# A change to a kernel

A Trainium2 kernel in raw Bass. Each change is traced through the code before it is run; then its result is given, and at the end why.

## The inputs

From the reference program:

~~~python
kernel_name = 'mk_lm_tower_d1_tok_ids768_r4_b79e98'
~~~

The reference program's inputs, by name, type and shape:

~~~text
x: int32 [2, 1024]
L0_tok_link_ids: int32 [8]
L0_tok_wte: float32 [50257, 192]
L0_tok_gamma: float32 [192]
L0_tok_beta: float32 [192]
L0_tok_W_proj: float32 [512, 192]
L0_tok_W_val: float32 [512, 192]
L0_tok_W_out: float32 [192, 512]
L0_tok_value_traces: float32 [8, 64, 64]
L0_attn_W_qkv: float32 [192, 576]
L0_attn_b_qkv: float32 [576]
L0_attn_W_proj: float32 [192, 192]
L0_attn_b_proj: float32 [192]
L0_attn_W_gp: float32 [192, 49]
L0_attn_alpha: float32 []
L0_ffn_phi: float32 [64, 16, 192]
L0_ffn_ln_g: float32 [64, 192]
L0_ffn_ln_b: float32 [64, 192]
L0_ffn_w1: float32 [64, 192, 384]
L0_ffn_b1: float32 [64, 384]
L0_ffn_w2: float32 [64, 384, 192]
L0_ffn_b2: float32 [64, 192]
~~~

## The kernel

This version passes the check below. Parts that the changes do not touch are left out, as marked.

~~~python
from contextlib import ExitStack
import concourse.bass as bass
from concourse import mybir
F32 = mybir.dt.float32
F32R = mybir.dt.float32r
I32 = mybir.dt.int32
ALU = mybir.AluOpType
ACT = mybir.ActivationFunctionType
AX = mybir.AxisListType.X
P = 128
def build(nc, a, out):
    NB, S = a["x"].shape
    D = a["L0_tok_wte"].shape[1]
    HD = a["L0_tok_W_proj"].shape[0]
    HEADS, DT, _ = a["L0_tok_value_traces"].shape
    G = a["L0_attn_W_gp"].shape[1]
    NE, NP, _ = a["L0_ffn_phi"].shape
    HID = a["L0_ffn_w1"].shape[2]
    NL = a["L0_tok_link_ids"].shape[0]
    DB = D - P
    Q = 64
    KT = S // P
    NT = NB * KT
    C = S // Q
    SLOTS = C + 1
    HP = HD // P
    PC = P + 3 * DB + 2
    CB1, CB2 = P, P + 2 * DB
    W2N = D + G + 1
    NS = NE * NP
    ST = NS // P
    EPT = P // NP
    GE = 4
    NG = NE // GE
    DH = D // 2
    HC = HID // P
    SCALE = float(D) ** -0.5
    TRACE_LR, TRACE_DECAY, ERASE_LR = 0.1, 0.99, 1.0
# ... lines 39 to 42 left out
    moe_in = ExitStack()
    def sb(name, shape, dt=F32, where=None):
        return (where or ctx).enter_context(nc.sbuf_tensor(name, shape, dt))
    def sem(name):
        return ctx.enter_context(nc.semaphore(name))
    with ctx:
        ident = sb("ident", [P, P])
        res = sb("res", [P, NT, D])
# ... lines 51 to 53 left out
        lnT = sb("lnT", [DH, 4, NE])
        st6 = sb("st6", [P, NT, 6])
        mv = sb("mv", [P, NT, 2])
        ve = sb("ve", [P, NT])
        rstd = sb("rstd", [P, NT])
        nmr = sb("nmr", [P, NT])
        mhalf = sb("mhalf", [P, 32])
# ... lines 61 to 97 left out
        XH = sb("XH", [P, 2, NB * SLOTS * Q], F32R, front)
        XL = sb("XL", [P, 2, NB * SLOTS * Q], F32R, front)
# ... lines 100 to 154 left out
        ec = sb("ec", [P, NT, NS])
        rsC = sb("rsC", [P, NT])
        riC = sb("riC", [P, NT])
        nmC = sb("nmC", [P, NT])
        nmD = sb("nmD", [P, NB * ST])
        csD = sb("csD", [P, NB * ST])
        ciD = sb("ciD", [P, NB * ST])
        xsT = sb("xsT", [DH + 1, 2, NE, NB, NP])
        xs = sb("xs", [P, 2, D])
# ... lines 164 to 166 left out
        ls = sb("ls", [P, KT, NS], where=moe_in)
        dt_ = sb("dt_", [P, S], where=moe_in)
        ds = sb("ds", [P, KT, P], where=moe_in)
        x2 = sb("x2", [P, NT, D], where=moe_in)
        x2t = sb("x2t", [P, 2, P + 2 * DB], where=moe_in)
        X2H = sb("X2H", [P, 2, 2, P], F32R, moe_in)
        X2L = sb("X2L", [P, 2, 2, P], F32R, moe_in)
        moe_in.close()
        RING = 3
# ... lines 176 to 184 left out
        ys_dram = nc.dram_tensor("ys_dram", [NG, P, D], F32, kind="Internal").ap()
        ps = ctx.enter_context(nc.psum_tensor("ps", [P, 8, 512], F32))
        def bank(k, n=1):
            return ps[:, k:k + n, :].rearrange("p k c -> p (k c)")
        names = """in_ids in_tok in_mix in_attn in_phi barrier
# ... lines 190 to 200 left out
            f_stats f_rstd  x2t_ready x2T_filled x2h_ready x2l_ready l_filled  lmax_ready c_exp
            dT_filled dmax_ready d_exp d_filled d_copied_a d_copied_v xs_filled xs_sum xs_scaled xs_stats xs_rstd xs_norm xsT_filled
            xsT_ready xsT_ones
# ... lines 204 to 210 left out
        ENGINES = 5
        def meet(eng, n):
            eng.drain().then_inc(m["barrier"], 1)
            eng.wait_ge(m["barrier"], ENGINES * n)
        block = ctx.enter_context(nc.Block())
        SETUP = ["wpA", "wpB1", "wpB2", "wqT", "wkT", "wvT3", "kA", "kB1", "kB2", "vA", "vB1", "vB2",
                 "wvA", "wvB", "woA", "woB", "bpA", "bpB", "nA", "nB1", "nB2"]
        at = {n: k for k, n in enumerate(SETUP)}
        def setup_bank(name):
            return bank(6 + at[name] % 2)
        @block.sync
        def _(sp):
# ... lines 223 to 225 left out
            sp.dma_start(ids[P - 1:P, C:C + 2], x_rows[P - 1:P, 0:2]).then_inc(m["in_ids"], 16)
            sp.dma_start(ident[:], a["c_ident"]).then_inc(m["in_ids"], 16)
            sp.dma_start(links[:], a["L0_tok_link_ids"].unsqueeze(0).broadcast_to([P, NL])).then_inc(m["in_tok"], 16)
            sp.dma_start(valid[:], a["c_valid"]).then_inc(m["in_tok"], 16)
            sp.dma_start(gam[:], a["L0_tok_gamma"].unsqueeze(0).broadcast_to([P, D])).then_inc(m["in_tok"], 16)
# ... lines 231 to 289 left out
        def _(pool):
            pc = [0]
            def link(ins):
                pc[0] += 1
                ins.then_inc(m["p_chain"], 1)
                pool.wait_ge(m["p_chain"], pc[0])
            nc.gpsimd.memset(ones[:], 1.0).then_inc(m["ones_ready"], 1)
            link(nc.gpsimd.memset(mhalf[:], -0.5))
            pool.wait_ge(m["idx_ready"], 1)
            for i in range(NB * (KT + 1)):
                nc.gpsimd.indirect_dma_start(
                    tok[:, i, :], None, a["L0_tok_wte"], bass.IndirectOffsetOnAxis(ap=idx[:, i:i + 1], axis=0)
                ).then_inc(gathered[i], 16)
            nc.gpsimd.memset(XL[DB:P, 1, :].bitcast(F32), 1.0).then_inc(m["xl_ones"], 1)
            pool.wait_ge(m["xl_ones"], 1)
            nc.gpsimd.memset(X1L[DB:P, 1, :].bitcast(F32), 1.0).then_inc(m["xl_ones"], 1)
            pool.wait_ge(m["xl_ones"], 2)
            def rsqrt(i, eps):
                link(nc.gpsimd.tensor_scalar(ve[:, i:i + 1], mv[:, i, 1:2], eps, None, ALU.add))
                return nc.gpsimd.tensor_tensor(rstd[:, i:i + 1], ve[:, i:i + 1], mhalf[:, 0:1], ALU.pow)
            def head_factors(i):
                pool.wait_ge(m["q_normed"], i + 1)
                link(nc.gpsimd.tensor_scalar(fac[:, i, :], ss[:, i, :], 1e-16, None, ALU.max))
                link(nc.gpsimd.tensor_tensor(fac[:, i, :], fac[:, i, :], mhalf[:, 0:HEADS], ALU.pow))
                nc.gpsimd.tensor_scalar(fac[:, i, :], fac[:, i, :], mask[:, i:i + 1], None, ALU.mult).then_inc(m["q_fac"], 1)
            pool.wait_ge(m["mask_ready"], 1)
            for s in range(NT + 4):
                if s < NT:
                    pool.wait_ge(m["front_stats"], s + 1)
                    link(rsqrt(s, 1e-5))
                    nc.gpsimd.tensor_scalar(rm[:, s:s + 1], rstd[:, s:s + 1], mask[:, s:s + 1], None,
                                            ALU.mult).then_inc(m["front_rstd"], 1)
                if 3 <= s < NT + 3:
                    head_factors(s - 3)
            def ln_factors(i, eps, done):
                link(rsqrt(i, eps))
                nc.gpsimd.tensor_scalar(nmr[:, i:i + 1], mv[:, i, 0:1], rstd[:, i:i + 1], -1.0,
                                        ALU.mult, ALU.mult).then_inc(done, 1)
            for i in range(NT):
                pool.wait_ge(m["h_stats"], i + 1)
                ln_factors(i, 1e-5, m["h_rstd"])
            meet(pool, 1)
            nc.gpsimd.memset(gw[:], 0.0).then_inc(m["half_ready"], 1)
            pool.wait_ge(m["ph_summed"], 1)
            link(nc.gpsimd.tensor_scalar(prs[:], pss[:], 1e-6, None, ALU.add))
            nc.gpsimd.tensor_tensor(prs[:].rearrange("p c k -> p (c k)"), prs[:].rearrange("p c k -> p (c k)"),
                                    mhalf[:, 0:2 * NP], ALU.pow).then_inc(m["ph_rsqrt"], 1)
            meet(pool, 2)
            nc.gpsimd.memset(xsT[DH:DH + 1, 1, :, :, :], 1.0).then_inc(m["xsT_ones"], 1)
            pool.wait_ge(m["xsT_ones"], 1)
            for b in range(NB):
                for k in range(KT):
                    i = b * KT + k
                    pool.wait_ge(m["f_stats"], i + 1)
                    ln_factors(i, 1e-5, m["f_rstd"])
                for t in range(ST):
                    pool.wait_ge(m["xs_stats"], b * ST + t + 1)
                    ln_factors(b * ST + t, 1e-5, m["xs_rstd"])
            meet(pool, 3)
        @block.tensor
        def _(pe):
            mm = nc.tensor.matmul
            def fill(name):
                k = at[name]
                if k >= 2:
                    pe.wait_ge(m["setup_taken"], k - 1)
                return setup_bank(name)
            def filled(ins):
                ins.then_inc(m["setup_filled"], 1)
            def permute(dst, src, n):
                for b in range(NB):
                    for jj in range(2):
                        last = mm(dst[jj * Q:(jj + 1) * Q, b * n:(b + 1) * n], ident[:, b * Q:(b + 1) * Q],
                                  src[:, jj:2 * n:2], start=True, stop=True)
                return last
            def product(dst, xH, xL, wAh, wAl, wB1, wB2):
                mm(dst, xH(0, P), wAh, start=True, stop=False)
                mm(dst, xH(0, P), wAl, start=False, stop=False)
                mm(dst, xL(0, P), wAh, start=False, stop=False)
                mm(dst, xH(1, P), wB1, start=False, stop=False)
                return mm(dst, xL(1, DB + 2), wB2, start=False, stop=True)
# ... lines 371 to 417 left out
            def slots(b, s):
                lo = (b * SLOTS + s) * Q
                return slice(lo, lo + P)
            gram = bank(4)[:, 0:HP * DT].rearrange("p (t c) -> p t c", t=HP)
            cpr = bank(5)
            def tok_T(i):
                pe.wait_ge(m["xh_ready"], i + 1)
                if i >= 2:
                    pe.wait_ge(m["xl_ready"], i - 1)
                d = bank(i % 2)
                nc.tensor.transpose(d[:, 0:P], xh[:, i % 3, 0:P], ident[:])
                nc.tensor.transpose(d[:, P:2 * P], xh[:, i % 3, P:P + 2 * DB], ident[:]).then_inc(m["xT_filled"], 1)
            def cprime(i):
                b, k = divmod(i, KT)
                nxt = b * (KT + 1) + k + 1
                pe.wait_ge(gathered[nxt], 16)
                mm(cpr[:, 0:D], xm[:, i % 3, 0:P], tok[:, nxt, :], start=(i == 0), stop=False, skip_group_check=True)
                mm(cpr[0:DB + 1, 256:256 + D], xm[:, i % 3, P:D + 1], tok[:, nxt, :], start=False, stop=False,
                   skip_group_check=True).then_inc(m["cprime_done"], 1)
            def q_proj(i):
                b, k = divmod(i, KT)
                pe.wait_ge(m["xl_ready"], i + 1)
                if i >= 2:
                    pe.wait_ge(m["qe_ready"], i - 1)
                c = slots(b, 2 * k + 1)
                product(bank(2 + i % 2), lambda h, n: XH[0:n, h, c], lambda h, n: XL[0:n, h, c],
                        wpAh[:], wpAl[:], wpB1[:], wpB2[:]).then_inc(m["q_filled"], 1)
            def grams(i):
                pe.wait_ge(m["qe_ready"], i + 1)
                for h in range(HEADS):
                    t, r = divmod(h, 2)
                    q = qe[:, i % 2, h * DT:(h + 1) * DT]
                    last = mm(gram[r * DT:(r + 1) * DT, t, :], q, q, start=(i == 0 and t == 0), stop=False,
                              skip_group_check=True)
                last.then_inc(m["gram_done"], 1)
# ... lines 453 to 501 left out
            def x1_T(i):
                pe.wait_ge(m["x1_ready"], i + 1)
                if i >= 2:
                    pe.wait_ge(m["x1l_ready"], i - 1)
                d = bank(3 + i % 2)
                nc.tensor.transpose(d[:, 0:P], x1t[:, i % 3, 0:P], ident[:])
                nc.tensor.transpose(d[:, P:2 * P], x1t[:, i % 3, P:P + 2 * DB], ident[:]).then_inc(m["x1T_filled"], 1)
            def value_proj(i):
                pe.wait_ge(m["x1l_ready"], i + 1)
                if i >= 2:
                    pe.wait_ge(m["pr_taken"], i - 1)
                c = slice(i * P, (i + 1) * P)
                product(bank(5 + i % 2)[:, 0:W2N], lambda h, n: X1H[0:n, h, c], lambda h, n: X1L[0:n, h, c],
                        vAh[:], vAl[:], vB1[:], vB2[:]).then_inc(m["pr_filled"], 1)
# ... lines 516 to 623 left out
            def x2_T(i):
                pe.wait_ge(m["x2t_ready"], i + 1)
                if i >= 2:
                    pe.wait_ge(m["x2l_ready"], i - 1)
                d = bank(6 + i % 2)
                nc.tensor.transpose(d[:, 0:P], x2t[:, i % 2, 0:P], ident[:])
                nc.tensor.transpose(d[:, P:2 * P], x2t[:, i % 2, P:P + 2 * DB], ident[:]).then_inc(m["x2T_filled"], 1)
            def logits(i):
                pe.wait_ge(m["x2l_ready"], i + 1)
                if i >= 2:
                    pe.wait_ge(m["c_exp"], i - 1)
                for hf in range(2):
                    d = bank(2 * (i % 2) + hf)
                    c = slice(hf * 512, (hf + 1) * 512)
                    xHt, xLt = X2H[:, i % 2], X2L[:, i % 2]
                    mm(d, xHt[:, 0, :], phAh[:, c], start=True, stop=False)
                    mm(d, xHt[:, 0, :], phAl[:, c], start=False, stop=False)
                    mm(d, xLt[:, 0, :], phAh[:, c], start=False, stop=False)
                    mm(d, xHt[:, 1, :], phB[:, c], start=False, stop=False)
                    last = mm(d, xLt[0:DB, 1, :], phB[0:DB, c], start=False, stop=True)
                last.then_inc(m["l_filled"], 1)
            def logits_T(j):
                b, t = divmod(j, ST)
                if t >= 2:
                    pe.wait_ge(m["d_exp"], j - 1)
                for k in range(KT):
                    last = nc.tensor.transpose(bank(2 * (t % 2) + k // 4)[:, (k % 4) * P:(k % 4 + 1) * P],
                                               ls[:, k, t * P:(t + 1) * P], ident[:])
                last.then_inc(m["dT_filled"], 1)
            def dispatch_T(j):
                b, t = divmod(j, ST)
                pe.wait_ge(m["d_exp"], j + 1)
                if j >= 1:
                    pe.wait_ge(m["d_copied_a"], j)
                    pe.wait_ge(m["d_copied_v"], j)
                for k in range(KT):
                    last = nc.tensor.transpose(bank(4 + k // 4)[:, (k % 4) * P:(k % 4 + 1) * P],
                                               dt_[:, k * P:(k + 1) * P], ident[:])
                    if k % 4 == 3:
                        last.then_inc(m["d_filled"], 1)
            def dispatch(j):
                b, t = divmod(j, ST)
                if j >= 1:
                    pe.wait_ge(m["xs_scaled"], j)
                for k in range(KT):
                    if k == 0:
                        pe.wait_ge(m["d_copied_a"], j + 1)
                    if k == KT // 2:
                        pe.wait_ge(m["d_copied_v"], j + 1)
                    last = mm(bank(6)[:, 0:D], ds[:, k, :], x2[:, b * KT + k, :], start=(k == 0), stop=(k == KT - 1))
                last.then_inc(m["xs_filled"], 1)
            def xs_T(j):
                pe.wait_ge(m["xs_norm"], j + 1)
                if j >= 1:
                    pe.wait_ge(m["xsT_ready"], j)
                d = bank(7)
                nc.tensor.transpose(d[0:DH, 0:P], xs[:, j % 2, 0:DH], ident[:])
                nc.tensor.transpose(d[0:DH, P:2 * P], xs[:, j % 2, DH:D], ident[:]).then_inc(m["xsT_filled"], 1)
            for b in range(NB):
                if b:
                    pe.wait_ge(m["xsT_ready"], b * ST)
                    pe.wait_ge(m["xs_scaled"], b * ST)
                for s in range(KT + 1):
                    if s < KT:
                        x2_T(b * KT + s)
                    if s >= 1:
                        logits(b * KT + s - 1)
                pe.wait_ge(m["c_exp"], (b + 1) * KT)
                pe.wait_ge(m["lmax_ready"], (b + 1) * KT)
                for s in range(ST + 2):
                    j = b * ST + s
                    if 1 <= s < ST + 1:
                        dispatch_T(j - 1)
                    if s < ST:
                        logits_T(j)
                    if 1 <= s < ST + 1:
                        dispatch(j - 1)
                    if s >= 2:
                        xs_T(j - 2)
            meet(pe, 3)
            def hidden(g):
                r = g % RING
                pe.wait_ge(w_loaded[r], 16 * (3 + GE) * (g // RING + 1))
                if g >= 1:
                    pe.wait_ge(m["hid_gelu"], g)
                for half in range(2):
                    n = DH + half
                    for j in range(GE):
                        last = mm(bank(0)[32 * j:32 * j + 32, 0:HID],
                                  xsT[0:n, half, GE * g + j, :, :].rearrange("d b s -> d (b s)"),
                                  w1r[r][0:n, j, half, :], start=(half == 0), stop=(half == 1),
                                  tile_position=(0, 32 * j))
                last.then_inc(m["hid_filled"], 1)
            def hidden_T(g):
                pe.wait_ge(m["hid_gelu"], g + 1)
                if g >= 1:
                    pe.wait_ge(m["hT_ready"], g)
                for c in range(HC):
                    last = nc.tensor.transpose(bank(1)[:, c * P:(c + 1) * P], hs[:, g % 2, c * P:(c + 1) * P], ident[:])
                last.then_inc(m["hT_filled"], 1)
# ... lines 724 to 751 left out
            LAG = 4
# ... lines 753 to 764 left out
        def _(act):
            sc = nc.scalar
            ac = [0]
            def link(ins):
                ac[0] += 1
                ins.then_inc(m["a_chain"], 1)
                act.wait_ge(m["a_chain"], ac[0])
# ... lines 772 to 830 left out
            def group_weights(i):
                act.wait_ge(m["gw_filled"], i + 1)
                if i >= 1:
                    act.wait_ge(m["z_ready"], i)
                sc.copy(gws[:], bank(2, 2)).then_inc(m["gw_copied"], 1)
            def exps(i):
                act.wait_ge(m["norm_ready"], i + 1)
                sc.activation(zz[:, i % 2, :], zz[:, i % 2, :], ACT.Exp, bias=nmx[:, i:i + 1],
                              accum_out=rsum[:, i:i + 1]).then_inc(m["e_ready"], 1)
            def turn(i):
                act.wait_ge(m["et_filled"], 2 * i + 1)
                if i >= 1:
                    act.wait_ge(m["o_filled"], i)
                sc.copy(et[:, 0:KT // 2, :].rearrange("p k c -> p (k c)"), bank(4)).then_inc(m["et_copied_a"], 1)
            for s in range(NT + 1):
                if s >= 1:
# ... lines 847 to 851 left out
            def x2_tile(i):
                act.wait_ge(m["f_rstd"], i + 1)
                if i >= 2:
                    act.wait_ge(m["x2T_filled"], i - 1)
                sc.activation(x2[:, i, :], res[:, i, :], ACT.Identity, bias=nmr[:, i:i + 1], scale=rstd[:, i:i + 1])
                sc.activation(x2t[:, i % 2, 0:D], res[:, i, :], ACT.Identity, bias=nmr[:, i:i + 1], scale=rstd[:, i:i + 1])
                sc.activation(x2t[:, i % 2, D:D + DB], res[:, i, P:D], ACT.Identity, bias=nmr[:, i:i + 1],
                              scale=rstd[:, i:i + 1]).then_inc(m["x2t_ready"], 1)
            def x2_hi(i):
                act.wait_ge(m["x2T_filled"], i + 1)
                if i >= 2:
                    act.wait_ge(m["l_filled"], i - 1)
                sc.copy(X2H[:, i % 2, :, :], bank(6 + i % 2)[:, 0:2 * P].rearrange("p (h c) -> p h c", h=2)
                        ).then_inc(m["x2h_ready"], 1)
            def c_exps(i):
                act.wait_ge(m["lmax_ready"], i + 1)
                sc.activation(ec[:, i, :], bank(2 * (i % 2), 2), ACT.Exp, bias=nmC[:, i:i + 1],
                              accum_out=rsC[:, i:i + 1]).then_inc(m["c_exp"], 1)
            for b in range(NB):
                for s in range(KT + 2):
                    if s < KT:
                        x2_tile(b * KT + s)
                    if 1 <= s < KT + 1:
                        x2_hi(b * KT + s - 1)
                    if s >= 2:
                        c_exps(b * KT + s - 2)
                for s in range(ST + 2):
                    j = b * ST + s
                    if s < ST:
                        act.wait_ge(m["dmax_ready"], j + 1)
                        if s >= 1:
                            act.wait_ge(m["d_filled"], 2 * j)
                        sc.activation(dt_[:], bank(2 * (s % 2), 2), ACT.Exp, bias=nmD[:, j:j + 1],
                                      accum_out=csD[:, j:j + 1]).then_inc(m["d_exp"], 1)
                        act.wait_ge(m["d_filled"], 2 * j + 1)
                        if j >= 1:
                            act.wait_ge(m["xs_filled"], j)
                        sc.copy(ds[:, 0:KT // 2, :].rearrange("p k c -> p (k c)"), bank(4)).then_inc(m["d_copied_a"], 1)
                    if 1 <= s < ST + 1:
                        q = j - 1
                        act.wait_ge(m["xs_filled"], q + 1)
                        act.wait_ge(m["xs_sum"], q + 1)
                        if q >= 2:
                            act.wait_ge(m["xsT_filled"], q - 1)
                        sc.activation(xs[:, q % 2, :], bank(6)[:, 0:D], ACT.Copy, scale=ciD[:, q:q + 1]
                                      ).then_inc(m["xs_scaled"], 1)
            meet(act, 3)
            def gelus(g):
                act.wait_ge(m["hid_filled"], g + 1)
                if g >= 2:
                    act.wait_ge(m["hT_filled"], g - 1)
                sc.activation(hs[:, g % 2, :], bank(0)[:, 0:HID], ACT.Gelu).then_inc(m["hid_gelu"], 1)
            def c_turn(u):
                act.wait_ge(m["cT_filled"], u + 1)
                if u >= 2:
                    act.wait_ge(m["yp_filled"], KT * (u - 1))
                sc.copy(ct[:, u % 2].rearrange("p k c -> p (k c)"), bank(3, 2)).then_inc(m["cT_copied"], 1)
            LAG = 4
            for s in range(NG + LAG):
# ... lines 911 to 915 left out
        def _(dve):
            v = nc.vector
            vc = [0]
            def link(ins):
                vc[0] += 1
                ins.then_inc(m["v_chain"], 1)
                dve.wait_ge(m["v_chain"], vc[0])
            def bc(ap, shape):
                return ap.broadcast_to(shape)
# ... lines 925 to 949 left out
            def take(name):
                dve.wait_ge(m["setup_filled"], at[name] + 1)
                return setup_bank(name)
            def taken(ins):
                ins.then_inc(m["setup_taken"], 1)
            def f(ap):
                return ap.bitcast(F32)
# ... lines 957 to 992 left out
            def stats(i):
                t = (i // KT) * (KT + 1) + i % KT
                dve.wait_ge(gathered[t], 16)
                link(v.bn_stats(st6[:, i, :], tok[:, t, :]))
                v.bn_aggr(mv[:, i, :], st6[:, i, :]).then_inc(m["front_stats"], 1)
# ... lines 998 to 1022 left out
            def norms(i):
                dve.wait_ge(m["q_squared"], i + 1)
                v.tensor_reduce(ss[:, i, :], sq[:, i % 2, :].rearrange("p (h c) -> p h c", h=HEADS), AX,
                                ALU.add).then_inc(m["q_normed"], 1)
            def erase_q(i):
                dve.wait_ge(m["q_fac"], i + 1)
                if i >= 2:
                    dve.wait_ge(m["gram_done"], i - 1)
                v.tensor_tensor(qe[:, i % 2, :].rearrange("p (h c) -> p h c", h=HEADS),
                                bank(2 + i % 2).rearrange("p (h c) -> p h c", h=HEADS),
                                bc(fac[:, i, :].unsqueeze(2), [P, HEADS, DT]), ALU.mult).then_inc(m["qe_ready"], 1)
# ... lines 1034 to 1138 left out
            def turn(i):
                dve.wait_ge(m["et_filled"], 2 * i + 2)
                if i >= 1:
                    dve.wait_ge(m["o_filled"], i)
                v.tensor_copy(et[:, KT // 2:KT, :].rearrange("p k c -> p (k c)"), bank(5)).then_inc(m["et_copied_v"], 1)
            def weight(i):
                dve.wait_ge(m["e_ready"], i + 1)
                link(v.reciprocal(rinv[:, i:i + 1], rsum[:, i:i + 1]))
                link(v.tensor_scalar(cn[:, i:i + 1], rinv[:, i:i + 1], aw[:, 3:4], None, ALU.mult))
            def finish(i):
                d = bank(6 + i % 2)
                dve.wait_ge(m["o_filled"], i + 1)
                link(v.tensor_tensor(res[:, i, :], d[:, 256:256 + D], res[:, i, :], ALU.add))
                v.scalar_tensor_tensor(res[:, i, :], d[:, 0:D], cn[:, i:i + 1], res[:, i, :], ALU.mult,
                                       ALU.add).then_inc(m["o_taken"], 1)
            for s in range(NT + 1):
                if s >= 1:
# ... lines 1156 to 1163 left out
            def f_stats(i):
                link(v.bn_stats(st6[:, i, :], res[:, i, :]))
                v.bn_aggr(mv[:, i, :], st6[:, i, :]).then_inc(m["f_stats"], 1)
            def x2_lo(i):
                dve.wait_ge(m["x2h_ready"], i + 1)
                d = bank(6 + i % 2)
                if i >= 2:
                    dve.wait_ge(m["l_filled"], i - 1)
                v.tensor_tensor(X2L[:, i % 2, 0, :], d[:, 0:P], f(X2H[:, i % 2, 0, :]), ALU.subtract)
                v.tensor_tensor(X2L[0:DB, i % 2, 1, :], d[0:DB, P:2 * P], f(X2H[0:DB, i % 2, 1, :]), ALU.subtract
                                ).then_inc(m["x2l_ready"], 1)
            def l_tile(i):
                b, k = divmod(i, KT)
                dve.wait_ge(m["l_filled"], i + 1)
                if b and k == 0:
                    dve.wait_ge(m["dT_filled"], ST * b)
                d = bank(2 * (i % 2), 2)
                link(v.tensor_reduce(nmC[:, i:i + 1], d, AX, ALU.max, negate=True))
                v.tensor_copy(ls[:, k, :], d).then_inc(m["lmax_ready"], 1)
            for b in range(NB):
                for s in range(KT + 2):
                    if s < KT:
                        if b:
                            dve.wait_ge(m["xs_norm"], ST)
                        f_stats(b * KT + s)
                    if 1 <= s < KT + 1:
                        x2_lo(b * KT + s - 1)
                    if s >= 2:
                        l_tile(b * KT + s - 2)
                for s in range(ST + 2):
                    j = b * ST + s
                    if s < ST:
                        dve.wait_ge(m["dT_filled"], j + 1)
                        v.tensor_reduce(nmD[:, j:j + 1], bank(2 * (s % 2), 2), AX, ALU.max, negate=True
                                        ).then_inc(m["dmax_ready"], 1)
                        dve.wait_ge(m["d_filled"], 2 * j + 2)
                        if j >= 1:
                            dve.wait_ge(m["xs_filled"], j)
                        v.tensor_copy(ds[:, KT // 2:KT, :].rearrange("p k c -> p (k c)"), bank(5)).then_inc(m["d_copied_v"], 1)
                    if 1 <= s < ST + 1:
                        q = j - 1
                        dve.wait_ge(m["d_exp"], q + 1)
                        v.reciprocal(ciD[:, q:q + 1], csD[:, q:q + 1]).then_inc(m["xs_sum"], 1)
                        dve.wait_ge(m["xs_scaled"], q + 1)
                        link(v.bn_stats(st6[:, q, :], xs[:, q % 2, :]))
                        v.bn_aggr(mv[:, q, :], st6[:, q, :]).then_inc(m["xs_stats"], 1)
                        dve.wait_ge(m["xs_rstd"], q + 1)
                        v.tensor_scalar(xs[:, q % 2, :], xs[:, q % 2, :], rstd[:, q:q + 1], nmr[:, q:q + 1], ALU.mult,
                                        ALU.add).then_inc(m["xs_norm"], 1)
                    if s >= 2:
                        q = j - 2
                        bq_, t = divmod(q, ST)
                        dve.wait_ge(m["xsT_filled"], q + 1)
                        for half in range(2):
                            e = slice(EPT * t, EPT * (t + 1))
                            dst = xsT[0:DH, half, e, bq_, :]
                            src = bank(7)[0:DH, half * P:(half + 1) * P].rearrange("d (e s) -> d e s", s=NP)
                            link(v.tensor_tensor(dst, src, bc(lnT[:, half, e].unsqueeze(2), [DH, EPT, NP]), ALU.mult))
                            last = v.tensor_tensor(dst, dst, bc(lnT[:, 2 + half, e].unsqueeze(2), [DH, EPT, NP]), ALU.add)
                        last.then_inc(m["xsT_ready"], 1)
            v.reciprocal(riC[:], rsC[:])
            meet(dve, 3)
            def h_turn(g):
                dve.wait_ge(m["hT_filled"], g + 1)
                if g >= 2:
                    dve.wait_ge(m["y_filled"], g - 1)
                v.tensor_copy(hT[:, g % 2].rearrange("p c r -> p (c r)"), bank(1)[:, 0:HC * P]).then_inc(m["hT_ready"], 1)
            def y_bias(g):
                dve.wait_ge(m["y_filled"], g + 1)
                if g >= 2:
                    dve.wait_ge(ys_stored[g % 2], 16 * (g // 2))
                v.tensor_tensor(ysb[:, g % 2, :], bank(2)[:, 0:D], b2r[g % RING][:], ALU.add).then_inc(m["y_ready"], 1)
            def add_up(u):
                t, b = divmod(u, NB)
# ... lines 1238 to 1244 left out
            LAG = 4
# ... lines 1246 to 1252 left out
INPUTS = ["x", "L0_tok_link_ids", "L0_tok_wte", "L0_tok_gamma", "L0_tok_beta", "L0_tok_W_proj", "L0_tok_W_val",
# ... lines 1254 to 1256 left out
def kernel(**inputs):
# ... lines 1258 to 1269 left out
    for n, v in data.items():
        arrays[f"in_{n}"] = v
        args[n] = nc.dram_tensor(f"in_{n}", v.shape, mybir.dt.from_np(v.dtype), kind="ExternalInput").ap()
    out = nc.dram_tensor("out", [nb, s, d], F32, kind="ExternalOutput").ap()
# ... lines 1274 to 1277 left out
~~~

## The check

Each version is built for the chip and then run in the instruction-level simulator with its race detector on. The run must end, and the outputs must be finite and agree with the reference within bounds. A version can fail by a data race, a semaphore race, a deadlock, NaN or inf, wrong values, a read of memory that it has not written, or a refusal by the build. The simulator fills memory that was never written with NaN and refuses most reads of bytes that still belong to an earlier tile.

## Change 1, to the kernel above

~~~diff
--- before.py
+++ after.py
@@ -156,21 +156,21 @@
         rsC = sb("rsC", [P, NT])
         riC = sb("riC", [P, NT])
         nmC = sb("nmC", [P, NT])
-        nmD = sb("nmD", [P, NB * ST])
-        csD = sb("csD", [P, NB * ST])
-        ciD = sb("ciD", [P, NB * ST])
         xsT = sb("xsT", [DH + 1, 2, NE, NB, NP])
-        xs = sb("xs", [P, 2, D])
         w1r = [sb("w1r0", [DH + 1, GE, 2, HID])]
         w2r = [sb("w2r0", [P, GE, HC, D])]
         b2r = [sb("b2r0", [P, D])]
         ls = sb("ls", [P, KT, NS], where=moe_in)
-        dt_ = sb("dt_", [P, S], where=moe_in)
-        ds = sb("ds", [P, KT, P], where=moe_in)
-        x2 = sb("x2", [P, NT, D], where=moe_in)
-        x2t = sb("x2t", [P, 2, P + 2 * DB], where=moe_in)
+        top = sb("top", [P, NS], where=moe_in)
+        ctop = sb("ctop", [P, NS], where=moe_in)
+        x2 = sb("x2", [P, NT, 1 + P + 2 * DB], where=moe_in)
         X2H = sb("X2H", [P, 2, 2, P], F32R, moe_in)
         X2L = sb("X2L", [P, 2, 2, P], F32R, moe_in)
+        xs = sb("xs", [P, ST, D], where=moe_in)
+        ci = sb("ci", [P, NB, ST], where=moe_in)
+        xst6 = sb("xst6", [P, ST, 6], where=moe_in)
+        xmv = sb("xmv", [P, ST, 2], where=moe_in)
+        xve = sb("xve", [P, ST], where=moe_in)
         moe_in.close()
         RING = 3
         for r in range(1, RING):
@@ -198,9 +198,9 @@
             u_filled u_taken qp_filled qph_taken qpl_taken  alpha_exp
             s_filled gw_filled gw_copied z_ready e_ready et_filled et_copied_a et_copied_v o_filled o_taken
             norm_ready  ph_filled ph_copied ph_squared ph_summed ph_rsqrt ph_scaled ph_hi  ln_filled ln_taken
-            f_stats f_rstd  x2t_ready x2T_filled x2h_ready x2l_ready l_filled  lmax_ready c_exp
-            dT_filled dmax_ready d_exp d_filled d_copied_a d_copied_v xs_filled xs_sum xs_scaled xs_stats xs_rstd xs_norm xsT_filled
-            xsT_ready xsT_ones
+            f_stats f_rstd x2_ready x2t_ready x2T_filled x2h_ready x2l_ready l_filled l_copied lmax_ready c_exp
+            top_ready ctop_ready d_shifted d_exp dispatched xs_taken xs_ready xs_stats xs_rstd xs_norm xsT_filled
+            xsT_ready xsT_ones x2l_ones
             hid_filled hid_gelu hT_filled hT_ready y_filled y_ready cT_filled cT_copied
             yp_filled yp_taken   stored""".split()
         m = {n: sem(n) for n in names}
@@ -213,6 +213,8 @@
             eng.drain().then_inc(m["barrier"], 1)
             eng.wait_ge(m["barrier"], ENGINES * n)
         block = ctx.enter_context(nc.Block())
+        def logit_bank(i):
+            return 4 if i < KT and i % 2 else 0
         SETUP = ["wpA", "wpB1", "wpB2", "wqT", "wkT", "wvT3", "kA", "kB1", "kB2", "vA", "vB1", "vB2",
                  "wvA", "wvB", "woA", "woB", "bpA", "bpB", "nA", "nB1", "nB2"]
         at = {n: k for k, n in enumerate(SETUP)}
@@ -334,17 +336,33 @@
             link(nc.gpsimd.tensor_scalar(prs[:], pss[:], 1e-6, None, ALU.add))
             nc.gpsimd.tensor_tensor(prs[:].rearrange("p c k -> p (c k)"), prs[:].rearrange("p c k -> p (c k)"),
                                     mhalf[:, 0:2 * NP], ALU.pow).then_inc(m["ph_rsqrt"], 1)
+            for i in range(NT):
+                pool.wait_ge(m["f_stats"], i + 1)
+                ln_factors(i, 1e-5, m["f_rstd"])
             meet(pool, 2)
             nc.gpsimd.memset(xsT[DH:DH + 1, 1, :, :, :], 1.0).then_inc(m["xsT_ones"], 1)
             pool.wait_ge(m["xsT_ones"], 1)
+            for i in range(NT):
+                pool.wait_ge(m["x2_ready"], i + 1)
+                nc.gpsimd.tensor_copy(x2[:, i, 1 + D:1 + D + DB], x2[:, i, 1 + P:1 + D]).then_inc(m["x2t_ready"], 1)
+            def all_tokens_top(b):
+                pool.wait_ge(m["x2t_ready"], NT)
+                pool.wait_ge(m["top_ready"], KT * (b + 1))
+                if b:
+                    pool.wait_ge(m["d_shifted"], KT * b)
+                nc.gpsimd.partition_all_reduce(ctop[:], top[:], P, bass.bass_isa.ReduceOp.max).then_inc(m["ctop_ready"], 1)
+                pool.wait_ge(m["ctop_ready"], b + 1)
+            def xs_factors(b):
+                pool.wait_ge(m["xs_stats"], b + 1)
+                link(nc.gpsimd.tensor_scalar(xve[:], xmv[:, :, 1], 1e-5, None, ALU.add))
+                nc.gpsimd.tensor_tensor(xve[:], xve[:], mhalf[:, 0:ST], ALU.pow).then_inc(m["xs_rstd"], 1)
+            all_tokens_top(0)
+            for k in range(KT):
+                pool.wait_ge(m["c_exp"], k + 1)
+                nc.gpsimd.tensor_tensor(ls[:, k, :], ls[:, k, :], ctop[:], ALU.subtract).then_inc(m["d_shifted"], 1)
+            all_tokens_top(1)
             for b in range(NB):
-                for k in range(KT):
-                    i = b * KT + k
-                    pool.wait_ge(m["f_stats"], i + 1)
-                    ln_factors(i, 1e-5, m["f_rstd"])
-                for t in range(ST):
-                    pool.wait_ge(m["xs_stats"], b * ST + t + 1)
-                    ln_factors(b * ST + t, 1e-5, m["xs_rstd"])
+                xs_factors(b)
             meet(pool, 3)
         @block.tensor
         def _(pe):
@@ -625,15 +643,17 @@
                 pe.wait_ge(m["x2t_ready"], i + 1)
                 if i >= 2:
                     pe.wait_ge(m["x2l_ready"], i - 1)
-                d = bank(6 + i % 2)
-                nc.tensor.transpose(d[:, 0:P], x2t[:, i % 2, 0:P], ident[:])
-                nc.tensor.transpose(d[:, P:2 * P], x2t[:, i % 2, P:P + 2 * DB], ident[:]).then_inc(m["x2T_filled"], 1)
+                d = bank(2 + i % 2)
+                nc.tensor.transpose(d[:, 0:P], x2[:, i, 1:1 + P], ident[:])
+                nc.tensor.transpose(d[:, P:2 * P], x2[:, i, 1 + P:1 + P + 2 * DB], ident[:]).then_inc(m["x2T_filled"], 1)
             def logits(i):
                 pe.wait_ge(m["x2l_ready"], i + 1)
-                if i >= 2:
-                    pe.wait_ge(m["c_exp"], i - 1)
+                if i >= 1:
+                    n = i if i > KT else i - 1
+                    if n:
+                        pe.wait_ge(m["l_copied"], n)
                 for hf in range(2):
-                    d = bank(2 * (i % 2) + hf)
+                    d = bank(logit_bank(i) + hf)
                     c = slice(hf * 512, (hf + 1) * 512)
                     xHt, xLt = X2H[:, i % 2], X2L[:, i % 2]
                     mm(d, xHt[:, 0, :], phAh[:, c], start=True, stop=False)
@@ -642,64 +662,44 @@
                     mm(d, xHt[:, 1, :], phB[:, c], start=False, stop=False)
                     last = mm(d, xLt[0:DB, 1, :], phB[0:DB, c], start=False, stop=True)
                 last.then_inc(m["l_filled"], 1)
-            def logits_T(j):
-                b, t = divmod(j, ST)
-                if t >= 2:
-                    pe.wait_ge(m["d_exp"], j - 1)
-                for k in range(KT):
-                    last = nc.tensor.transpose(bank(2 * (t % 2) + k // 4)[:, (k % 4) * P:(k % 4 + 1) * P],
-                                               ls[:, k, t * P:(t + 1) * P], ident[:])
-                last.then_inc(m["dT_filled"], 1)
-            def dispatch_T(j):
-                b, t = divmod(j, ST)
-                pe.wait_ge(m["d_exp"], j + 1)
-                if j >= 1:
-                    pe.wait_ge(m["d_copied_a"], j)
-                    pe.wait_ge(m["d_copied_v"], j)
-                for k in range(KT):
-                    last = nc.tensor.transpose(bank(4 + k // 4)[:, (k % 4) * P:(k % 4 + 1) * P],
-                                               dt_[:, k * P:(k + 1) * P], ident[:])
-                    if k % 4 == 3:
-                        last.then_inc(m["d_filled"], 1)
-            def dispatch(j):
-                b, t = divmod(j, ST)
-                if j >= 1:
-                    pe.wait_ge(m["xs_scaled"], j)
-                for k in range(KT):
-                    if k == 0:
-                        pe.wait_ge(m["d_copied_a"], j + 1)
-                    if k == KT // 2:
-                        pe.wait_ge(m["d_copied_v"], j + 1)
-                    last = mm(bank(6)[:, 0:D], ds[:, k, :], x2[:, b * KT + k, :], start=(k == 0), stop=(k == KT - 1))
-                last.then_inc(m["xs_filled"], 1)
-            def xs_T(j):
-                pe.wait_ge(m["xs_norm"], j + 1)
-                if j >= 1:
-                    pe.wait_ge(m["xsT_ready"], j)
-                d = bank(7)
-                nc.tensor.transpose(d[0:DH, 0:P], xs[:, j % 2, 0:DH], ident[:])
-                nc.tensor.transpose(d[0:DH, P:2 * P], xs[:, j % 2, DH:D], ident[:]).then_inc(m["xsT_filled"], 1)
-            for b in range(NB):
+            def dispatch(b, k):
+                i = b * KT + k
+                pe.wait_ge(m["d_exp"], i + 1)
+                if k == 0:
+                    if b:
+                        pe.wait_ge(m["xs_taken"], b)
+                    else:
+                        pe.wait_ge(m["l_copied"], KT)
+                for t in range(ST):
+                    d = bank(4 + t // 2)[:, (t % 2) * 256:(t % 2) * 256 + 1 + D]
+                    last = mm(d, ls[:, k, t * P:(t + 1) * P], x2[:, i, 0:1 + D], start=(k == 0 and t % 2 == 0),
+                              stop=(k == KT - 1), skip_group_check=True)
+                last.then_inc(m["dispatched"], 1)
+            def xs_T(b):
+                pe.wait_ge(m["xs_norm"], b + 1)
                 if b:
-                    pe.wait_ge(m["xsT_ready"], b * ST)
-                    pe.wait_ge(m["xs_scaled"], b * ST)
-                for s in range(KT + 1):
-                    if s < KT:
-                        x2_T(b * KT + s)
-                    if s >= 1:
-                        logits(b * KT + s - 1)
-                pe.wait_ge(m["c_exp"], (b + 1) * KT)
-                pe.wait_ge(m["lmax_ready"], (b + 1) * KT)
-                for s in range(ST + 2):
-                    j = b * ST + s
-                    if 1 <= s < ST + 1:
-                        dispatch_T(j - 1)
-                    if s < ST:
-                        logits_T(j)
-                    if 1 <= s < ST + 1:
-                        dispatch(j - 1)
-                    if s >= 2:
-                        xs_T(j - 2)
+                    pe.wait_ge(m["xsT_ready"], b)
+                for half in range(2):
+                    for t in range(ST):
+                        last = nc.tensor.transpose(bank(2 * half + t // 4)[0:DH, (t % 4) * P:(t % 4 + 1) * P],
+                                                   xs[:, t, half * DH:(half + 1) * DH], ident[:])
+                last.then_inc(m["xsT_filled"], 1)
+            pe.wait_ge(m["x2l_ones"], 1)
+            for s in range(KT + 1):
+                x2_T(s)
+                if s >= 1:
+                    logits(s - 1)
+            logits(KT)
+            dispatch(0, 0)
+            for s in range(1, KT):
+                x2_T(KT + s)
+                dispatch(0, s)
+                logits(KT + s)
+            pe.wait_ge(m["l_copied"], NT)
+            xs_T(0)
+            for k in range(KT):
+                dispatch(1, k)
+            xs_T(1)
             meet(pe, 3)
             def hidden(g):
                 r = g % RING
@@ -851,50 +851,50 @@
             meet(act, 2)
             def x2_tile(i):
                 act.wait_ge(m["f_rstd"], i + 1)
-                if i >= 2:
-                    act.wait_ge(m["x2T_filled"], i - 1)
-                sc.activation(x2[:, i, :], res[:, i, :], ACT.Identity, bias=nmr[:, i:i + 1], scale=rstd[:, i:i + 1])
-                sc.activation(x2t[:, i % 2, 0:D], res[:, i, :], ACT.Identity, bias=nmr[:, i:i + 1], scale=rstd[:, i:i + 1])
-                sc.activation(x2t[:, i % 2, D:D + DB], res[:, i, P:D], ACT.Identity, bias=nmr[:, i:i + 1],
-                              scale=rstd[:, i:i + 1]).then_inc(m["x2t_ready"], 1)
+                sc.activation(x2[:, i, 1:1 + D], res[:, i, :], ACT.Identity, bias=nmr[:, i:i + 1], scale=rstd[:, i:i + 1]
+                              ).then_inc(m["x2_ready"], 1)
             def x2_hi(i):
                 act.wait_ge(m["x2T_filled"], i + 1)
                 if i >= 2:
                     act.wait_ge(m["l_filled"], i - 1)
-                sc.copy(X2H[:, i % 2, :, :], bank(6 + i % 2)[:, 0:2 * P].rearrange("p (h c) -> p h c", h=2)
+                sc.copy(X2H[:, i % 2, :, :], bank(2 + i % 2)[:, 0:2 * P].rearrange("p (h c) -> p h c", h=2)
                         ).then_inc(m["x2h_ready"], 1)
             def c_exps(i):
                 act.wait_ge(m["lmax_ready"], i + 1)
-                sc.activation(ec[:, i, :], bank(2 * (i % 2), 2), ACT.Exp, bias=nmC[:, i:i + 1],
+                sc.activation(ec[:, i, :], ls[:, i % KT, :], ACT.Exp, bias=nmC[:, i:i + 1],
                               accum_out=rsC[:, i:i + 1]).then_inc(m["c_exp"], 1)
-            for b in range(NB):
-                for s in range(KT + 2):
-                    if s < KT:
-                        x2_tile(b * KT + s)
-                    if 1 <= s < KT + 1:
-                        x2_hi(b * KT + s - 1)
-                    if s >= 2:
-                        c_exps(b * KT + s - 2)
-                for s in range(ST + 2):
-                    j = b * ST + s
-                    if s < ST:
-                        act.wait_ge(m["dmax_ready"], j + 1)
-                        if s >= 1:
-                            act.wait_ge(m["d_filled"], 2 * j)
-                        sc.activation(dt_[:], bank(2 * (s % 2), 2), ACT.Exp, bias=nmD[:, j:j + 1],
-                                      accum_out=csD[:, j:j + 1]).then_inc(m["d_exp"], 1)
-                        act.wait_ge(m["d_filled"], 2 * j + 1)
-                        if j >= 1:
-                            act.wait_ge(m["xs_filled"], j)
-                        sc.copy(ds[:, 0:KT // 2, :].rearrange("p k c -> p (k c)"), bank(4)).then_inc(m["d_copied_a"], 1)
-                    if 1 <= s < ST + 1:
-                        q = j - 1
-                        act.wait_ge(m["xs_filled"], q + 1)
-                        act.wait_ge(m["xs_sum"], q + 1)
-                        if q >= 2:
-                            act.wait_ge(m["xsT_filled"], q - 1)
-                        sc.activation(xs[:, q % 2, :], bank(6)[:, 0:D], ACT.Copy, scale=ciD[:, q:q + 1]
-                                      ).then_inc(m["xs_scaled"], 1)
+            def l_copy(i):
+                b, k = divmod(i, KT)
+                act.wait_ge(m["l_filled"], i + 1)
+                if b:
+                    act.wait_ge(m["dispatched"], i - KT + 1)
+                sc.copy(ls[:, k, :], bank(logit_bank(i), 2)).then_inc(m["l_copied"], 1)
+            def d_exps(b, k):
+                i = b * KT + k
+                act.wait_ge(m["d_shifted"], i + 1)
+                sc.activation(ls[:, k, :], ls[:, k, :], ACT.Exp).then_inc(m["d_exp"], 1)
+            for s in range(KT + 2):
+                if s < KT:
+                    x2_tile(2 * s)
+                if 1 <= s < KT + 1:
+                    x2_hi(s - 1)
+                if 2 <= s:
+                    l_copy(s - 2)
+                if s >= 3:
+                    c_exps(s - 3)
+                if s < KT:
+                    x2_tile(2 * s + 1)
+            x2_hi(KT)
+            c_exps(KT - 1)
+            d_exps(0, 0)
+            for s in range(KT):
+                if s + 1 < KT:
+                    x2_hi(KT + s + 1)
+                    d_exps(0, s + 1)
+                l_copy(KT + s)
+                c_exps(KT + s)
+            for k in range(KT):
+                d_exps(1, k)
             meet(act, 3)
             def gelus(g):
                 act.wait_ge(m["hid_filled"], g + 1)
@@ -1151,6 +1151,9 @@
                 link(v.tensor_tensor(res[:, i, :], d[:, 256:256 + D], res[:, i, :], ALU.add))
                 v.scalar_tensor_tensor(res[:, i, :], d[:, 0:D], cn[:, i:i + 1], res[:, i, :], ALU.mult,
                                        ALU.add).then_inc(m["o_taken"], 1)
+                dve.wait_ge(m["o_taken"], i + 1)
+                link(v.bn_stats(st6[:, i, :], res[:, i, :]))
+                v.bn_aggr(mv[:, i, :], st6[:, i, :]).then_inc(m["f_stats"], 1)
             for s in range(NT + 1):
                 if s >= 1:
                     weight(s - 1)
@@ -1161,66 +1164,76 @@
                     finish(s - 1)
             meet(dve, 2)
             v.memset(f(X2L[DB:P, :, 1, :]), 1.0)
-            def f_stats(i):
-                link(v.bn_stats(st6[:, i, :], res[:, i, :]))
-                v.bn_aggr(mv[:, i, :], st6[:, i, :]).then_inc(m["f_stats"], 1)
+            v.memset(x2[:, :, 0:1], 1.0).then_inc(m["x2l_ones"], 1)
             def x2_lo(i):
                 dve.wait_ge(m["x2h_ready"], i + 1)
-                d = bank(6 + i % 2)
+                d = bank(2 + i % 2)
                 if i >= 2:
                     dve.wait_ge(m["l_filled"], i - 1)
                 v.tensor_tensor(X2L[:, i % 2, 0, :], d[:, 0:P], f(X2H[:, i % 2, 0, :]), ALU.subtract)
                 v.tensor_tensor(X2L[0:DB, i % 2, 1, :], d[0:DB, P:2 * P], f(X2H[0:DB, i % 2, 1, :]), ALU.subtract
                                 ).then_inc(m["x2l_ready"], 1)
-            def l_tile(i):
+            def l_max(i):
+                dve.wait_ge(m["l_copied"], i + 1)
+                v.tensor_reduce(nmC[:, i:i + 1], ls[:, i % KT, :], AX, ALU.max, negate=True
+                                ).then_inc(m["lmax_ready"], 1)
+            def l_top(i):
                 b, k = divmod(i, KT)
-                dve.wait_ge(m["l_filled"], i + 1)
-                if b and k == 0:
-                    dve.wait_ge(m["dT_filled"], ST * b)
-                d = bank(2 * (i % 2), 2)
-                link(v.tensor_reduce(nmC[:, i:i + 1], d, AX, ALU.max, negate=True))
-                v.tensor_copy(ls[:, k, :], d).then_inc(m["lmax_ready"], 1)
-            for b in range(NB):
-                for s in range(KT + 2):
-                    if s < KT:
-                        if b:
-                            dve.wait_ge(m["xs_norm"], ST)
-                        f_stats(b * KT + s)
-                    if 1 <= s < KT + 1:
-                        x2_lo(b * KT + s - 1)
-                    if s >= 2:
-                        l_tile(b * KT + s - 2)
-                for s in range(ST + 2):
-                    j = b * ST + s
-                    if s < ST:
-                        dve.wait_ge(m["dT_filled"], j + 1)
-                        v.tensor_reduce(nmD[:, j:j + 1], bank(2 * (s % 2), 2), AX, ALU.max, negate=True
-                                        ).then_inc(m["dmax_ready"], 1)
-                        dve.wait_ge(m["d_filled"], 2 * j + 2)
-                        if j >= 1:
-                            dve.wait_ge(m["xs_filled"], j)
-                        v.tensor_copy(ds[:, KT // 2:KT, :].rearrange("p k c -> p (k c)"), bank(5)).then_inc(m["d_copied_v"], 1)
-                    if 1 <= s < ST + 1:
-                        q = j - 1
-                        dve.wait_ge(m["d_exp"], q + 1)
-                        v.reciprocal(ciD[:, q:q + 1], csD[:, q:q + 1]).then_inc(m["xs_sum"], 1)
-                        dve.wait_ge(m["xs_scaled"], q + 1)
-                        link(v.bn_stats(st6[:, q, :], xs[:, q % 2, :]))
-                        v.bn_aggr(mv[:, q, :], st6[:, q, :]).then_inc(m["xs_stats"], 1)
-                        dve.wait_ge(m["xs_rstd"], q + 1)
-                        v.tensor_scalar(xs[:, q % 2, :], xs[:, q % 2, :], rstd[:, q:q + 1], nmr[:, q:q + 1], ALU.mult,
-                                        ALU.add).then_inc(m["xs_norm"], 1)
-                    if s >= 2:
-                        q = j - 2
-                        bq_, t = divmod(q, ST)
-                        dve.wait_ge(m["xsT_filled"], q + 1)
-                        for half in range(2):
-                            e = slice(EPT * t, EPT * (t + 1))
-                            dst = xsT[0:DH, half, e, bq_, :]
-                            src = bank(7)[0:DH, half * P:(half + 1) * P].rearrange("d (e s) -> d e s", s=NP)
-                            link(v.tensor_tensor(dst, src, bc(lnT[:, half, e].unsqueeze(2), [DH, EPT, NP]), ALU.mult))
-                            last = v.tensor_tensor(dst, dst, bc(lnT[:, 2 + half, e].unsqueeze(2), [DH, EPT, NP]), ALU.add)
-                        last.then_inc(m["xsT_ready"], 1)
+                if k == 0:
+                    if b:
+                        dve.wait_ge(m["ctop_ready"], b)
+                    v.tensor_copy(top[:], ls[:, 0, :]).then_inc(m["top_ready"], 1)
+                else:
+                    dve.wait_ge(m["top_ready"], i)
+                    v.tensor_tensor(top[:], top[:], ls[:, k, :], ALU.max).then_inc(m["top_ready"], 1)
+            def xs_tiles(b):
+                acc = bank(4, 4).rearrange("p (t c) -> p t c", c=256)
+                dve.wait_ge(m["dispatched"], KT * (b + 1))
+                if b:
+                    dve.wait_ge(m["xsT_filled"], b)
+                link(v.reciprocal(ci[:, b, :], acc[:, :, 0]))
+                v.tensor_tensor(xs[:], acc[:, :, 1:1 + D], bc(ci[:, b, :].unsqueeze(2), [P, ST, D]), ALU.mult
+                                ).then_inc(m["xs_taken"], 1)
+                dve.wait_ge(m["xs_taken"], b + 1)
+                for t in range(ST):
+                    last = v.bn_stats(xst6[:, t, :], xs[:, t, :])
+                link(last)
+                for t in range(ST):
+                    last = v.bn_aggr(xmv[:, t, :], xst6[:, t, :])
+                last.then_inc(m["xs_stats"], 1)
+                dve.wait_ge(m["xs_rstd"], b + 1)
+                for t in range(ST):
+                    last = v.tensor_scalar(xs[:, t, :], xs[:, t, :], xmv[:, t, 0:1], xve[:, t:t + 1], ALU.subtract, ALU.mult)
+                last.then_inc(m["xs_norm"], 1)
+            def xsT_tiles(b):
+                dve.wait_ge(m["xsT_filled"], b + 1)
+                for half in range(2):
+                    dst = xsT[0:DH, half, :, b, :]
+                    src = bank(2 * half, 2)[0:DH, :].rearrange("d (e s) -> d e s", s=NP)
+                    link(v.tensor_tensor(dst, src, bc(lnT[:, half, :].unsqueeze(2), [DH, NE, NP]), ALU.mult))
+                    last = v.tensor_tensor(dst, dst, bc(lnT[:, 2 + half, :].unsqueeze(2), [DH, NE, NP]), ALU.add)
+                last.then_inc(m["xsT_ready"], 1)
+            for s in range(KT + 2):
+                if 1 <= s < KT + 1:
+                    x2_lo(s - 1)
+                if s >= 2:
+                    l_max(s - 2)
+                    l_top(s - 2)
+            x2_lo(KT)
+            for s in range(KT):
+                l_max(KT + s)
+                if s + 1 < KT:
+                    x2_lo(KT + s + 1)
+                l_top(KT + s)
+            xs_tiles(0)
+            dve.wait_ge(m["ctop_ready"], 2)
+            for k in range(KT):
+                dve.wait_ge(m["c_exp"], KT + k + 1)
+                v.tensor_tensor(ls[:, k, :], ls[:, k, :], ctop[:], ALU.subtract).then_inc(m["d_shifted"], 1)
+                if k == 0:
+                    xsT_tiles(0)
+            xs_tiles(1)
+            xsT_tiles(1)
             v.reciprocal(riC[:], rsC[:])
             meet(dve, 3)
             def h_turn(g):
~~~

### Trace

1. The diff, in order.
- Buffers: removes `nmD`, `csD`, `ciD`, `dt_`, `ds`, `x2t`. Adds `top`, `ctop`, a wider `x2`, `xs` with `ST` tiles, `ci`, `xst6`, `xmv`, `xve`, all under `moe_in`.
- Semaphores: 24 names become 25 in the changed lines.
- `logit_bank`: banks 4-5 for odd i below `KT`, otherwise 0-1.
- Pool: f-factors move before meet 2; tail copy of x2, `partition_all_reduce`, shift of `ls` for b=0, `xs_factors`.
- PE: `x2_T` uses banks 2-3, logits read new waits, `dispatch` accumulates in banks 4-7, `xs_T` uses banks 0-3.
- ACT: one x2 write, `l_copy`, `d_exps`, a new order.
- DVE: f statistics in `finish`, memset of x2 column 0, `l_max`, `l_top`, `xs_tiles`, `xsT_tiles`.

2. Sizes. `all_tokens_top(1)` fixes NB=2. The logits halves give NS=1024, ST=8; the banks for S-wide data give S=1024, KT=8, NT=16. D=192, DB=64, DH=96 fits every slice (the `256:256+D` columns, `DH+1`). `mhalf[:, 0:2 * NP]` against width 32, and 32-row groups of `b s`, give NP=16, NE=64. `x2` has 1+128+128=257 columns, and `1+D:1+D+DB` is 193:257, inside.

3. Space. Removed `moe_in` items: 4096+4096+12288+2048=22528 bytes. Added: 4096+4096+16448+6144+64+192+64+32=31136. Permanent removals are 192+1536=1728. Net growth at that point is 6880 bytes. The full total needs unprinted allocations and HID; `moe_in` also shares room with later rings. The total cannot be formed, so this stays a small risk.

4. Does the early f-factor code damage live data? `finish(i)` waits `o_taken` i+1, links `bn_stats`, then `bn_aggr` increments `f_stats`. Pool reaches its loop after `ph_rsqrt`, then writes `ve`, `rstd`, `nmr`. The h-factors were produced before `meet(pool, 1)`. The ACT readers of those are in left-out lines; nothing printed after meet 1 and before meet 2 reads them. DVE needs nothing from Pool's new loop, so no cycle is added there.

5. Who writes x2? DVE writes column 0 and increments `x2l_ones`; ACT writes 1:193 and increments `x2_ready`; Pool waits i+1 and writes 193:257. `x2_T(i)` waits `x2t_ready` i+1 and reads 1:257, with PE having first passed `x2l_ones`. The X2L memset carries no increment of its own, but the Trainium skill gives VectorE a strict FIFO queue and the later memset carries one. Rows 64-127 of X2L are not even read, since logits use `xLt[0:DB, 1, :]`. The transposed second half holds the tail twice, as phB needs. Each Q7 core copies its own partitions.

6. Logit banks. i=1: n=0, bank 4 unused since meet 2. i=2: n=1, bank 0 of logits 0 copied. i=7: n=6, so logits 5 in bank 4 is copied. i=8: n=7 because `i > KT` is false; the previous user of bank 0 is logits 6, copied at count 7. i=9: n=9 covers logits 8. i=15: n=15 covers logits 14. Closed by `pe.wait_ge(m["l_copied"], n)`.

7. Banks 2-3. ACT reads in `x2_hi(i)`, DVE reads after `x2h_ready` i+1, and PE refills after `x2l_ready` i-1, which comes after both reads. X2H/X2L slots are rewritten only after `l_filled` i-1. No two engines meet on one bank.

8. Dispatch banks and flags. Is a second group in one bank lost? At k=0, t=0 starts at bank 4, columns 0:193, and clears the bits of the bank over all four quadrants. t=1 writes 256:449 without start; its bits are clear, so it overwrites. The Trainium skill on PSUM gives exactly this idiom, with disjoint columns. k=1..7 add. For b=0, `l_copied` >= 8 covers logits 7 in banks 4-5. For b=1, `xs_taken` >= 1 covers both DVE reads, the reciprocal being linked ahead.

9. Does ls survive in place? Slot k, b=0: ACT copies; DVE does max and top; ACT c_exps; Pool shifts after `top_ready` 8 and `c_exp` k+1; ACT exps after `d_shifted` k+1; PE dispatches after `d_exp` k+1. `l_copy(8+k)` waits `dispatched` >= k+1. For b=1, DVE shifts after `ctop_ready` 2 and `c_exp` 9+k. Every link has a wait.

10. top and ctop. `l_top(8)` overwrites `top` only after `ctop_ready` 1. Later updates wait for `top_ready` i, the count of all previous updates. The second all-reduce overwrites `ctop` after `d_shifted` 8, so Pool's subtractions are complete across cores. The first shift waits on `ctop_ready` 1, the semaphore wait that the GPSIMD page requires for cross-core data.

11. Two engines raise `d_shifted`. Can ACT's wait for a value up to 8 be met by DVE? DVE starts only after `ctop_ready` 2, issued after Pool saw `d_shifted` 8. Values 9-16 are DVE's alone. No ambiguity.

12. First trips for deadlock. PE x2_T(0), x2_T(1), logits(0) needs x2_hi(0) and x2_lo(0), both at s=1. logits(2) needs l_copy(0) at ACT s=2. At the boundary, ACT s=9 does l_copy(7), c_exps(6), then x2_hi(8), whose transpose PE did at s=8. DVE's x2_lo(8) follows l_top(7), which waits on l_copy(7), and logits 7 was issued before logits 8. logits(8) proceeds.

13. Middle trip. dispatch(0,0) needs `d_exp` 1: c_exps(7), then Pool's shift with top_ready 8. PE x2_T(9) follows; ACT x2_hi(9), d_exps(0,1), l_copy(8) needs `dispatched` 1 and `l_filled` 9, both earlier on PE. DVE l_max(8) then x2_lo(9) releases logits(9). ACT x2_hi(10) waits x2_T(10), after logits(9), already free. The pattern repeats to l_copy(15), needing `dispatched` 8, met by d_exps(0,7) at s=6.

14. Last trips. xs_tiles(0) needs `xs_rstd` 1, and Pool is behind all_tokens_top(1): its `top_ready` 16 comes from l_top(15), issued before xs_tiles(0). PE xs_T(0) waits `l_copied` 16 and `xs_norm` 1; DVE shift 0, then `xsT_tiles(0)` gets its fill. dispatch(1,k) follows the shifts. xs_tiles(1) waits `dispatched` 16 and `xsT_filled` 1, which protects `xs`; xs_T(1) waits `xsT_ready` 1, protecting banks 0-3. All ends reach meet 3.

15. Arithmetic and legality. Column 0 sums exp over tokens; ctop is the token maximum per slot, so each sum is at least 1. `v.tensor_tensor(xs[:], acc..., bc(ci...))` has one PSUM input, as VectorE allows. Normalisation is (x-mean)*rstd with [P,1] scalars. `xmv[:, :, 1]` is [P,8] against `mhalf[:, 0:ST]`. Transposed tile t lands at column 128t, so e*16+s matches `(e s)`. Pool touches only SBUF. `xve` is rewritten only after `xs_stats` 2, past its reader. The Trainium skill does not say how the builder takes `partition_all_reduce`; this is a risk without evidence against it.

16. Weighing. No fault was met. The riskiest access is the reuse of `ls[:, k, :]` by `l_copy(8+k)`, closed by `act.wait_ge(m["dispatched"], i - KT + 1)`. The remaining doubts are the space total and the all-reduce call. The forecast is a pass.

Verdict before the run: it passes the check (chance of passing: 83 in 100).

### Result

The version passed the check.

## Why change 1 passed

A near version failed with a data race:

~~~text
RaceCondition: Single-core race (core 0)
READ(x2) without proper synchronization with prior op WRITE(x2) which is Activation instruction #173, but this READ is only synchronized with Activation instructions through #172.
Prior Instruction I-4153 : ACT Activation wait:S[f_rstd]>=2 out=[dt.float32@x2_set+258:[[4112, 128], [1, 192]]] in=[dt.float32@res_set+192:[[3072, 128], [1, 192]], dt.float32@nmr_set+1:[[16, 128], [1, 1]], dt.float32@rstd_set+1:[[16, 128], [1, 1]], 0] func=ActivationFunctionType.Identity  update:S[x2_ready]++1
[cut]
~~~

From that version to this one (the hunks that bear on the fault; 8 others are left out):

~~~diff
--- before.py
+++ after.py
@@ -878,13 +876,15 @@
             for s in range(KT + 2):
                 if s < KT:
-                    x2_tile(s)
+                    x2_tile(2 * s)
                 if 1 <= s < KT + 1:
                     x2_hi(s - 1)
-                if s >= 2:
+                if 2 <= s:
                     l_copy(s - 2)
-                    c_exps(s - 2)
+                if s >= 3:
+                    c_exps(s - 3)
                 if s < KT:
-                    x2_tile(KT + s)
+                    x2_tile(2 * s + 1)
             x2_hi(KT)
+            c_exps(KT - 1)
             d_exps(0, 0)
             for s in range(KT):
~~~

The place that could most easily have broken is the count on `x2_ready`. ACT raises it once per x2 tile, and Pool takes the n-th increment to mean tile n-1: `pool.wait_ge(m["x2_ready"], i + 1)` ahead of the copy from `x2[:, i, 1 + P:1 + D]`. That holds only if ACT issues tiles in ascending order. Here `x2_tile(2 * s)` followed by `x2_tile(2 * s + 1)` gives 0, 1, 2 up to 15.

The near version issued `x2_tile(s)` and `x2_tile(KT + s)`: 0, 8, 1, 9. A count of 2 was then met by tile 8 while tile 1 was unwritten. Its message fits: the write at `x2_set+258` is tile 1, column 1 (257+1), it waits `f_rstd` >= 2, and the read was ordered only through Activation #172, likely the tile 8 write. The reader is not named; it is likely Pool's tail copy for i=1. The rule is from the code: a wait for `i + 1` on a counting semaphore names tile i only if its increments come in tile order.

The other reuses hold as well. `l_copy` overwrites `ls` only after `dispatched` reaches `i - KT + 1`, and both shifts wait for `c_exp`.

On a chip. No chip run of this version is shown, and a pass in the simulator leaves that open.

The trace in hindsight. The forecast was right, but the order of the x2 tiles was never traced. Step 5 pairs `x2_ready` with "Pool waits i+1" and never runs the ACT loop that gives 0, 1, 2; steps 12 and 16 leave it out too. Steps 9 to 11 do close the reuse of `ls`, `top` and `ctop`.

Step 5 is false in "Rows 64-127 of X2L are not even read": that holds for half 1 (`xLt[0:DB, 1, :]`), while `xLt[:, 0, :]` reads all 128 rows of half 0. The same step's "as phB needs" rests on a left-out line, and so does step 4 on ACT readers. The pass settles the open doubts about space and about the builder taking `partition_all_reduce`.

To carry over. When a change moves a producer's tiles to another engine or interleaves two batches, list the producer's issue order and check that the n-th increment is the tile the consumer's `i + 1` wait stands for.
